# A change to a kernel

A Trainium2 kernel in Tile for eight cores. Each change is traced through the code before it is run; then its result is given, and at the end why.

## The inputs

From the reference program:

~~~python
kernel_name = 'mk_flamingo_gated_d1_seqx_r4_f8da83'
~~~

The reference program's inputs, by name, type and shape, before any split over the cores:

~~~text
x: bfloat16 [64, 128, 256]
ctx_1024: bfloat16 [64, 128, 256]
g_xattn: bfloat16 [1]
g_ffn: bfloat16 [1]
L0_ffn_w_router: bfloat16 [256, 16]
L0_ffn_b_router: bfloat16 [16]
L0_ffn_w1: bfloat16 [1024, 256]
L0_ffn_b1: bfloat16 [1024]
L0_ffn_w2: bfloat16 [256, 1024]
L0_ffn_b2: bfloat16 [256]
~~~

## The kernel

This version passes the check below.

~~~python
import numpy as np
from concourse import bass, mybir
from concourse.libnrt import get_dma_mask_from_physical, logical_to_physical_core_id, PhysicalAddress
BF = mybir.dt.bfloat16
F32 = mybir.dt.float32
ALU = mybir.AluOpType
AF = mybir.ActivationFunctionType
ENG = mybir.EngineType
NB, S, D, H, NH, NE = 8, 128, 256, 1024, 16, 16
NC = 8
BIG = -1.0e30
def input_shard_spec():
    sh = (("core_a", "core_b", "hbm"), None, None)
    return {"x": sh, "ctx_1024": sh}
def _consts(nc):
    import ml_dtypes
    ident = np.eye(128, dtype=np.float32)
    p = np.arange(128)
    par = np.stack([(p // 16) % 2 == 0, (p // 16) % 2 == 1], axis=1).astype(np.float32)
    ind = np.zeros((16, H), np.float32)
    for e in range(NE):
        ind[e, 64 * e:64 * (e + 1)] = 1.0
    return (
        nc.inline_tensor(ident.astype(ml_dtypes.bfloat16), "ident_c"),
        nc.inline_tensor(par, "par_c"),
        nc.inline_tensor(ind.astype(ml_dtypes.bfloat16), "ind_c"),
    )
def kernel(tc, ins, outs):
    nc = tc.nc
    out = outs[0]
    x_d, c_d = ins["x"], ins["ctx_1024"]
    ident_d, par_d, ind_d = _consts(nc)
    with (
        tc.sbuf_pool(name="const", bufs=1) as cp,
        tc.sbuf_pool(name="work", bufs=3) as wp,
        tc.sbuf_pool(name="pt", bufs=3) as ptp,
        tc.psum_pool(name="ps", bufs=2) as sp,
        tc.psum_pool(name="pm", bufs=1) as mp,
    ):
        ident = cp.tile([128, 128], BF, name="ident")
        par = cp.tile([128, 2], F32, name="par")
        ind = cp.tile([128, H], BF, name="ind")
        mks = [cp.tile([128, 128], BF, name=f"mk{i}") for i in range(3)]
        xt = [cp.tile([128, 2, D], BF, name=f"x{i}") for i in range(4)]
        vt = [cp.tile([128, 2, D + 16], BF, name=f"v{i}") for i in range(4)]
        w1n = cp.tile([128, 8, D], BF, name="w1n")
        w2n = cp.tile([128, 2, H], BF, name="w2n")
        wr = cp.tile([128, 2, NE], BF, name="wr")
        br = cp.tile([128, NE], BF, name="br")
        b2 = cp.tile([128, D], BF, name="b2")
        g = cp.tile([128, 2], BF, name="g")
        xv = x_d[:, :, :].rearrange("b s d -> s b d")
        cv = c_d[:, :, :].rearrange("b s d -> s b d")
        nc.gpsimd.memset(ind[:], 0.0)
        nc.sync.dma_start(out=xt[0][:, 0, :], in_=xv[:, 0, :])
        nc.sync.dma_start(out=ident[:], in_=ident_d[:, :])
        nc.sync.dma_start(out=vt[0][:, :, 0:D], in_=cv[:, 0:2, :])
        nc.sync.dma_start(out=par[:], in_=par_d[:, :])
        nc.sync.dma_start(out=xt[0][:, 1, :], in_=xv[:, 1, :])
        nc.sync.dma_start(out=w1n[:], in_=ins["L0_ffn_w1"][:, :].rearrange("(c p) d -> p c d", p=128))
        nc.sync.dma_start(out=xt[1][:], in_=xv[:, 2:4, :])
        nc.sync.dma_start(out=vt[1][:, :, 0:D], in_=cv[:, 2:4, :])
        nc.sync.dma_start(out=g[:, 0:1], in_=ins["g_xattn"][:].unsqueeze(0).to_broadcast([128, 1]))
        nc.sync.dma_start(out=g[:, 1:2], in_=ins["g_ffn"][:].unsqueeze(0).to_broadcast([128, 1]))
        nc.sync.dma_start(out=wr[:], in_=ins["L0_ffn_w_router"][:, :].rearrange("(c p) e -> p c e", p=128))
        nc.sync.dma_start(out=w2n[:], in_=ins["L0_ffn_w2"][:, :].rearrange("(c p) h -> p c h", p=128))
        nc.sync.dma_start(out=xt[2][:], in_=xv[:, 4:6, :])
        nc.sync.dma_start(out=br[:], in_=ins["L0_ffn_b_router"][:].unsqueeze(0).to_broadcast([128, NE]))
        nc.sync.dma_start(out=b2[:], in_=ins["L0_ffn_b2"][:].unsqueeze(0).to_broadcast([128, D]))
        nc.sync.dma_start(out=ind[1:17, :], in_=ind_d[:, :])
        nc.sync.dma_start(out=ind[0:1, :], in_=ins["L0_ffn_b1"][:].unsqueeze(0))
        nc.sync.dma_start(out=vt[2][:, :, 0:D], in_=cv[:, 4:6, :])
        nc.sync.dma_start(out=xt[3][:], in_=xv[:, 6:8, :])
        nc.sync.dma_start(out=vt[3][:, :, 0:D], in_=cv[:, 6:8, :])
        tg = cp.tile([128, 2], F32, name="tg")
        eps = cp.tile([128, 1], F32, name="eps")
        ones = cp.tile([128, 128], BF, name="ones")
        wrf = cp.tile([128, 2, NE], F32, name="wrf")
        wrh = cp.tile([128, 2, 2, NE], BF, name="wrh")
        w1T = cp.tile([128, 2, H], BF, name="w1T")
        w2T = cp.tile([128, 8, D], BF, name="w2T")
        recv = cp.tile([128, NC, NB, D], BF, name="recv")
        yo = [cp.tile([128, D], BF, name=f"yo{b}") for b in range(NB)]
        mv1 = [cp.tile([128, 2, 2], F32, name=f"mv1_{i}") for i in range(4)]
        nm1 = [cp.tile([128, 2], F32, name=f"nm1_{i}") for i in range(4)]
        rs1 = [cp.tile([128, 2], F32, name=f"rs1_{i}") for i in range(4)]
        xh = [cp.tile([128, D], BF, name=f"xh{b}") for b in range(NB)]
        bank = {"o": "a", "tx": "a", "lp": "a", "mT": "a", "hp0": "b", "tq": "b", "hp1": "c", "y": "d"}
        def mtile(name, tag=None):
            return mp.tile([128, 512], F32, name=name, tag=tag or bank[name])
        def mtile_bf(name, tag=None):
            return mp.tile([128, 1024], BF, name=name, tag=tag or bank[name])
        def X(b):
            return xt[b // 2][:, b % 2, :]
        def V(b):
            return vt[b // 2][:, b % 2, :]
        st = {}
        def ln1_stats_v(i, js=(0, 1)):
            for j in js:
                s6 = wp.tile([128, 6], F32, name="s6")
                nc.vector.bn_stats(s6[:], xt[i][:, j, :])
                nc.vector.bn_aggr(mv1[i][:, j, :], s6[:])
            w = slice(js[0], js[-1] + 1)
            nc.vector.tensor_scalar(nm1[i][:, w], mv1[i][:, w, 0], -1.0, None, ALU.mult)
        def ln1_stats_a(i, js=(0, 1)):
            w = slice(js[0], js[-1] + 1)
            nc.scalar.activation(rs1[i][:, w], mv1[i][:, w, 1], AF.Ln, bias=eps[:])
            nc.scalar.activation(rs1[i][:, w], rs1[i][:, w], AF.Exp, scale=-0.5)
        def ln1_stats(i, js=(0, 1)):
            ln1_stats_v(i, js)
            ln1_stats_a(i, js)
        def mvn(v):
            if ("mvn", v) not in st:
                st["mvn", v] = wp.tile([128, 2, 2], F32, name="mvn")
            return st["mvn", v]
        def ln1_next(b):
            s6 = wp.tile([128, 6], F32, name="s6")
            nc.vector.bn_stats(s6[:], X(b))
            yield
            mv = mvn(b - 4)
            nc.vector.bn_aggr(mv[:, 1, :], s6[:])
            yield
            nm = wp.tile([128, 1], F32, name="nmn")
            nc.vector.tensor_scalar(nm[:], mv[:, 1, 0:1], -1.0, None, ALU.mult)
            st["nm", b] = nm
            yield
        def ln1_apply(b, eng):
            i, j = b // 2, b % 2
            if b >= 4:
                eng.tensor_scalar(xh[b][:], X(b), st.pop(("nm", b))[:], st.pop(("rs", b))[:], ALU.add, ALU.mult)
                return
            eng.tensor_scalar(xh[b][:], X(b), nm1[i][:, j:j + 1], rs1[i][:, j:j + 1], ALU.add, ALU.mult)
        def T_pe(b):
            p = mtile_bf("tq")
            for c in range(2):
                nc.tensor.transpose(p[:, 128 * c:128 * c + 128], xh[b][:, 128 * c:128 * c + 128], ident[:])
            for c in range(2):
                nc.tensor.transpose(p[:, 256 + 128 * c:384 + 128 * c], V(b)[:, 128 * c:128 * c + 128], ident[:])
            st["tq", b] = p
        def T_ev(b):
            p = st.pop(("tq", b))
            kT = wp.tile([128, 2, 128], BF, name="kT")
            qT = wp.tile([128, 2, 2, 128], BF, name="qT")
            pq = p[:, 0:256].rearrange("p (c q) -> p c q", c=2)
            nc.vector.tensor_scalar(qT[:, :, 0, :], pq, par[:, 0:1], None, ALU.mult)
            yield
            nc.vector.tensor_scalar(qT[:, :, 1, :], pq, par[:, 1:2], None, ALU.mult)
            yield
            nc.vector.tensor_copy(kT[:], p[:, 256:512].rearrange("p (c q) -> p c q", c=2))
            st["qk", b] = (qT, kT)
            yield
        def S_pe(b):
            qT, kT = st.pop(("qk", b))
            ss = [sp.tile([128, 8, 128], F32, name="s") for _ in range(2)]
            for c in range(2):
                for t in range(2):
                    for g2 in range(2):
                        r = 32 * (2 * t + g2)
                        nc.tensor.matmul(
                            ss[t][:, 4 * g2 + 2 * c:4 * g2 + 2 * c + 2, :],
                            lhsT=kT[r:r + 32, c, :], rhs=qT[r:r + 32, c, :, :],
                            start=True, stop=True, tile_position=(r, 0))
            for t in range(2):
                st["s", b, t] = ss[t]
        def S_exp(b, t):
            P = ptp.tile([128, 8, 128], BF, name=f"P{t}")
            nc.scalar.activation(P[:], st.pop(("s", b, t))[:], AF.Exp, scale=0.25)
            st["P", b, t] = P
        def S_mask(b, t):
            P = st["P", b, t]
            nc.gpsimd.affine_select(out=P[:], in_=P[:], pattern=[[0, 8], [1, 128]], compare_op=ALU.is_ge,
                                    fill=0.0, base=0, channel_multiplier=-1)
        def PV_pe(b, t):
            if t == 0:
                st["o", b] = mtile("o")
            o = st["o", b]
            P = st.pop(("P", b, t))
            for i in range(8):
                g2, c, eo = (i >> 2) & 1, (i >> 1) & 1, i & 1
                h = 8 * c + 2 * (2 * t + g2) + eo
                rhs = V(b)[:, 16 * h:D + 16].rearrange("p (n d) -> p n d", d=16)[:, ::(16 - h), :]
                nc.tensor.matmul(o[:, 32 * h:32 * h + 32], lhsT=P[:, i, :], rhs=rhs, start=True, stop=True)
        def PV_ev(b):
            o = st.pop(("o", b))
            ov = o[:].rearrange("p (h n d) -> p h n d", h=16, n=2)
            a = wp.tile([128, D], BF, name="a")
            rd = wp.tile([128, 16, 1], F32, name="rd")
            nc.vector.reciprocal(rd[:], ov[:, :, 1, 0:1])
            yield
            nc.vector.scalar_tensor_tensor(a[:].rearrange("p (h d) -> p h d", h=16), ov[:, :, 0, :], tg[:, 0:1],
                                           rd[:].to_broadcast([128, 16, 16]), ALU.mult, ALU.mult)
            yield
            x1 = wp.tile([128, D], BF, name="x1")
            nc.vector.tensor_tensor(x1[:], a[:], X(b), ALU.add)
            st["x1", b] = [x1]
            yield
            s6 = wp.tile([128, 6], F32, name="s6f")
            mv = mvn(b)
            nc.vector.bn_stats(s6[:], x1[:])
            yield
            nc.vector.bn_aggr(mv[:, 0, :], s6[:])
            st["x1", b] += [mv]
            yield
            x1b = wp.tile([128, D], BF, name="x1b")
            nc.vector.tensor_tensor(x1b[:], x1[:], b2[:], ALU.add)
            st["x1b", b] = x1b
            yield
        def PV_rs(b):
            mv = st["x1", b][1]
            n = 2 if b + 4 < NB else 1
            lnv = wp.tile([128, 2], F32, name="lnv")
            rr = wp.tile([128, 2], F32, name="rr")
            r2g = wp.tile([128, 1], F32, name="r2g")
            mk = mks[b % 3]
            nc.scalar.activation(lnv[:, 0:n], mv[:, 0:n, 1], AF.Ln, bias=eps[:])
            nc.scalar.activation(rr[:, 0:n], lnv[:, 0:n], AF.Exp, scale=-0.5)
            r2 = rr[:, 0:1]
            if n == 2:
                st["rs", b + 4] = rr[:, 1:2]
            st["x1", b] += [r2, mk, r2g]
            yield
            nc.scalar.activation(mk[:, 0:1], lnv[:, 0:1], AF.Exp, scale=0.5)
            nc.scalar.activation(mk[:, 32:33], mv[:, 0, 0:1], AF.Copy)
            nc.scalar.activation(r2g[:], rr[:, 0:1], AF.Copy, scale=tg[:, 1:2])
            yield
        def X_pe(b):
            x1 = st["x1", b][0]
            p = mtile_bf("tx")
            for c in range(2):
                nc.tensor.transpose(p[:, 128 * c:128 * c + 128], x1[:, 128 * c:128 * c + 128], ident[:])
            st["tx", b] = p
        def X_ev(b):
            xT = wp.tile([128, 2, 128], BF, name="xT")
            nc.vector.tensor_copy(xT[:], st.pop(("tx", b))[:, 0:256].rearrange("p (c q) -> p c q", c=2))
            st["xT", b] = xT
        def R_pe(b):
            xT = st["xT", b]
            lp = mtile("lp")
            for c in range(2):
                for l in range(2):
                    nc.tensor.matmul(lp[:, 0:16], lhsT=xT[:, c, :], rhs=wrh[:, l, c, :], start=(c + l == 0),
                                     stop=(c + l == 2))
            st["lp", b] = lp
        def R_ev(b):
            _, _, r2, mk, _ = st["x1", b]
            lg = wp.tile([128, 16], F32, name="lg")
            nc.vector.scalar_tensor_tensor(lg[:], st.pop(("lp", b))[:, 0:16], r2, br[:], ALU.mult, ALU.add)
            yield
            m8 = wp.tile([128, 8], F32, name="m8")
            nc.vector.max(m8[:], lg[:])
            yield
            nc.vector.tensor_scalar(mk[:, 1:17], lg[:], m8[:, 3:4], BIG, ALU.is_lt, ALU.mult)
            yield
        def M_pe(b):
            p = mtile_bf("mT")
            nc.tensor.transpose(p[:, 0:128], st["x1", b][3][:], ident[:])
            st["mT", b] = p
        def M_ev(b):
            mT = wp.tile([128, 128], BF, name="mTs")
            nc.vector.tensor_copy(mT[:], st.pop(("mT", b))[:, 0:128])
            st["mTs", b] = mT
        def F1_pe(b, half):
            xT, mT = st["xT", b], st["mTs", b]
            hp = mtile(f"hp{half}")
            for jj in range(4):
                j = 4 * half + jj
                for c in range(2):
                    nc.tensor.matmul(hp[:, 128 * jj:128 * jj + 128], lhsT=w1T[:, c, 128 * j:128 * j + 128],
                                     rhs=xT[:, c, :], start=(c == 0), stop=False)
                nc.tensor.matmul(hp[:, 128 * jj:128 * jj + 128], lhsT=ind[:, 128 * j:128 * j + 128], rhs=mT[:],
                                 start=False, stop=True)
            st["hp", b, half] = hp
        def F1_ev(b, half):
            hT = wp.tile([128, 4, 128], BF, name=f"hT{half}")
            nc.scalar.activation(hT[:], st.pop(("hp", b, half))[:].rearrange("p (j q) -> p j q", j=4), AF.Relu)
            st["hT", b, half] = hT
        def F2_pe(b, half):
            if half == 0:
                st["y", b] = mtile("y")
            hT = st.pop(("hT", b, half))
            for jj in range(4):
                j = 4 * half + jj
                nc.tensor.matmul(st["y", b][:, 0:256], lhsT=hT[:, jj, :], rhs=w2T[:, j, :], start=(j == 0), stop=(j == 7))
        def F2_ev(b):
            _, _, _, _, r2g = st.pop(("x1", b))
            nc.vector.scalar_tensor_tensor(yo[b][:], st.pop(("y", b))[:, 0:256], r2g[:], st.pop(("x1b", b))[:], ALU.mult, ALU.add)
        def W1(c):
            p = mtile_bf("tw", "cd"[c])
            for j in range(8):
                nc.tensor.transpose(p[:, 128 * j:128 * j + 128], w1n[:, j, 128 * c:128 * c + 128], ident[:])
            nc.vector.tensor_copy(w1T[:, c, :], p[:])
        def W2(j2):
            p = mtile_bf("tw", "cd"[j2])
            for jj in range(4):
                j = 4 * j2 + jj
                for c in range(2):
                    nc.tensor.transpose(p[:, 256 * jj + 128 * c:256 * jj + 128 * c + 128],
                                        w2n[:, c, 128 * j:128 * j + 128], ident[:])
            nc.scalar.copy(w2T[:, 4 * j2:4 * j2 + 4, :], p[:].rearrange("p (j d) -> p j d", j=4))
        def WS():
            for k in range(2):
                p = mtile("ws", "cd"[k])
                for c in range(2):
                    nc.tensor.matmul(p[:], lhsT=ones[:], rhs=w1T[:, c, 512 * k:512 * k + 512], start=(c == 0),
                                     stop=(c == 1))
                nc.scalar.activation(ind[32:33, 512 * k:512 * k + 512], p[32:33, :], AF.Copy, scale=-256.0)
        def WR():
            p = mtile("wc", "a")
            for c in range(2):
                nc.tensor.matmul(p[:, 0:16], lhsT=ones[:], rhs=wr[:, c, :], start=(c == 0), stop=(c == 1))
            for c in range(2):
                nc.vector.tensor_tensor(wrf[:, c, :], wr[:, c, :], p[:, 0:16], ALU.subtract)
            nc.vector.tensor_copy(wrh[:, 0, :, :], wrf[:])
            nc.vector.tensor_tensor(wrh[:, 1, :, :], wrf[:], wrh[:, 0, :, :], ALU.subtract)
        def gates():
            nc.vector.tensor_scalar(tg[:], tg[:], 1.0, None, ALU.add)
            nc.vector.reciprocal(tg[:], tg[:])
            nc.vector.tensor_scalar(tg[:], tg[:], -2.0, 1.0, ALU.mult, ALU.add)
            nc.vector.tensor_scalar(b2[:], b2[:], tg[:, 1:2], None, ALU.mult)
        ovw = out[:, :, :].rearrange("(r b) s d -> s r b d", r=NC)
        phys = [logical_to_physical_core_id(n) for n in range(128)]
        def send(b):
            for arm in tc.SwitchCoreId([ENG.Pool, ENG.SP], n=128):
                r = arm.logical % 8
                root = phys[arm.logical - r]
                if r:
                    pa = PhysicalAddress.from_phys(root)
                    cc.remote_dma(recv[:, r, b, :], yo[b][:], remote_sem=cc.sems[b], pid=pa.pnc,
                                  routing_id=pa.rid, dma_engine_mask=get_dma_mask_from_physical(int(arm), root))
                else:
                    if b == 0:
                        cc.wait_entry_barrier(synchronizes=[])
                    nc.sync.dma_start(out=ovw[:, 0, b, :], in_=yo[b][:])
                    inc = sum(bin(get_dma_mask_from_physical(phys[arm.logical + q], root)).count("1")
                              for q in range(1, 8))
                    cc.wait_inc(cc.sems[b], inc, acquire=[recv[:, 1:8, b, :]])
                    nc.sync.dma_start(out=ovw[:, 1:8, b, :], in_=recv[:, 1:8, b, :])
        with tc.collective(replica_groups=[list(range(8))], shared_outs=[recv[:]], sems=NB) as cc:
            with tc.manual_schedule(engines={ENG.PE, ENG.Activation, ENG.DVE, ENG.Pool}):
                nc.vector.memset(eps[:], 1e-5)
                for m in mks:
                    nc.gpsimd.memset(m[:], 0.0)
                nc.vector.memset(ones[:], 1.0 / 256)
                nc.scalar.preload_act_table_set("natural_log_exp_and_others")
                for i in range(4):
                    nc.gpsimd.memset(vt[i][:, :, D:D + 16], 1.0)
                def go(g, n=9):
                    for _ in range(n):
                        if next(g, 1):
                            break
                ln1_stats(0, (0,))
                ln1_apply(0, nc.vector)
                ln1_stats(0, (1,))
                T_pe(0)
                go(T_ev(0))
                ln1_apply(1, nc.vector)
                S_pe(0)
                S_exp(0, 0)
                S_mask(0, 0)
                S_exp(0, 1)
                S_mask(0, 1)
                T_pe(1)
                ln1_stats_v(1)
                go(T_ev(1))
                ln1_stats_a(1)
                ln1_apply(2, nc.gpsimd)
                W1(0)
                S_pe(1)
                nc.scalar.activation(tg[:], g[:], AF.Exp, scale=2.0)
                S_exp(1, 0)
                S_mask(1, 0)
                S_exp(1, 1)
                ln1_apply(3, nc.gpsimd)
                S_mask(1, 1)
                gates()
                W1(1)
                PV_pe(0, 0)
                PV_pe(0, 1)
                pv = PV_ev(0)
                go(pv, 3)
                T_pe(2)
                te = T_ev(2)
                WR()
                W2(0)
                X_pe(0)
                go(te, 1)
                X_ev(0)
                go(te)
                S_pe(2)
                go(ln1_next(4))
                go(pv, 2)
                rs = PV_rs(0)
                go(rs, 1)
                R_pe(0)
                re = R_ev(0)
                S_exp(2, 0)
                S_mask(2, 0)
                go(re, 1)
                T_pe(3)
                te = T_ev(3)
                W2(1)
                go(rs, 1)
                S_exp(2, 1)
                go(te, 1)
                go(re, 1)
                go(te, 1)
                go(re, 1)
                go(te, 1)
                go(pv)
                WS()
                go(ln1_next(5))
                M_pe(0)
                M_ev(0)
                for v in range(1, NB + 1):
                    hv, hs, ht = v < NB, v + 2 < NB, v + 3 < NB
                    pv = te = re = rs = iter(())
                    if hv:
                        PV_pe(v, 0)
                        PV_pe(v, 1)
                        pv = PV_ev(v)
                    go(pv, 3)
                    F1_pe(v - 1, 0)
                    F1_ev(v - 1, 0)
                    if v + 3 < NB:
                        ln1_apply(v + 3, nc.gpsimd)
                    if v + 1 < NB:
                        S_mask(v + 1, 1)
                    if v >= 3:
                        send(v - 3)
                    if hs:
                        S_pe(v + 2)
                    if hv:
                        X_pe(v)
                        go(pv, 2)
                        X_ev(v)
                        rs = PV_rs(v)
                        go(rs, 1)
                    if v >= 2:
                        F2_ev(v - 2)
                    F1_pe(v - 1, 1)
                    F1_ev(v - 1, 1)
                    go(rs, 1)
                    if hv:
                        R_pe(v)
                        re = R_ev(v)
                    if hs:
                        S_exp(v + 2, 0)
                        S_mask(v + 2, 0)
                        S_exp(v + 2, 1)
                    if ht:
                        T_pe(v + 3)
                        te = T_ev(v + 3)
                    go(re, 1)
                    go(te, 1)
                    go(re, 1)
                    go(te, 1)
                    go(re, 1)
                    go(te, 1)
                    go(pv)
                    F2_pe(v - 1, 0)
                    F2_pe(v - 1, 1)
                    if hv:
                        M_pe(v)
                        M_ev(v)
                    if v + 5 < NB:
                        go(ln1_next(v + 5))
                F2_ev(NB - 1)
                send(NB - 2)
                send(NB - 1)
~~~

## The check

Each version is built for the chip and then run in the instruction-level simulator with its race detector on. The run must end, and the outputs must be finite and agree with the reference within bounds. A version can fail by a data race, a semaphore race, a deadlock, NaN or inf, wrong values, a read of memory that it has not written, or a refusal by the build. The simulator fills memory that was never written with NaN and refuses most reads of bytes that still belong to an earlier tile. Tile gives a tile its slot at its first write; tiles of one tag take their slots in the order in which the code first writes them, while other ready work may be reordered; a deadlock over slots is found when the kernel is built.

## Change 1, to the kernel above

~~~diff
--- before.py
+++ after.py
@@ -52,21 +52,22 @@
         xv = x_d[:, :, :].rearrange("b s d -> s b d")
         cv = c_d[:, :, :].rearrange("b s d -> s b d")
         nc.gpsimd.memset(ind[:], 0.0)
+        nc.scalar.preload_act_table_set("natural_log_exp_and_others")
         nc.sync.dma_start(out=xt[0][:, 0, :], in_=xv[:, 0, :])
         nc.sync.dma_start(out=ident[:], in_=ident_d[:, :])
         nc.sync.dma_start(out=vt[0][:, :, 0:D], in_=cv[:, 0:2, :])
         nc.sync.dma_start(out=par[:], in_=par_d[:, :])
         nc.sync.dma_start(out=xt[0][:, 1, :], in_=xv[:, 1, :])
+        nc.scalar.dma_start(out=wr[:], in_=ins["L0_ffn_w_router"][:, :].rearrange("(c p) e -> p c e", p=128))
         nc.sync.dma_start(out=w1n[:], in_=ins["L0_ffn_w1"][:, :].rearrange("(c p) d -> p c d", p=128))
+        nc.scalar.dma_start(out=g[:, 0:1], in_=ins["g_xattn"][:].unsqueeze(0).to_broadcast([128, 1]))
         nc.sync.dma_start(out=xt[1][:], in_=xv[:, 2:4, :])
+        nc.sync.dma_start(out=w2n[:], in_=ins["L0_ffn_w2"][:, :].rearrange("(c p) h -> p c h", p=128))
         nc.sync.dma_start(out=vt[1][:, :, 0:D], in_=cv[:, 2:4, :])
-        nc.sync.dma_start(out=g[:, 0:1], in_=ins["g_xattn"][:].unsqueeze(0).to_broadcast([128, 1]))
         nc.sync.dma_start(out=g[:, 1:2], in_=ins["g_ffn"][:].unsqueeze(0).to_broadcast([128, 1]))
-        nc.sync.dma_start(out=wr[:], in_=ins["L0_ffn_w_router"][:, :].rearrange("(c p) e -> p c e", p=128))
-        nc.sync.dma_start(out=w2n[:], in_=ins["L0_ffn_w2"][:, :].rearrange("(c p) h -> p c h", p=128))
+        nc.sync.dma_start(out=b2[:], in_=ins["L0_ffn_b2"][:].unsqueeze(0).to_broadcast([128, D]))
         nc.sync.dma_start(out=xt[2][:], in_=xv[:, 4:6, :])
         nc.sync.dma_start(out=br[:], in_=ins["L0_ffn_b_router"][:].unsqueeze(0).to_broadcast([128, NE]))
-        nc.sync.dma_start(out=b2[:], in_=ins["L0_ffn_b2"][:].unsqueeze(0).to_broadcast([128, D]))
         nc.sync.dma_start(out=ind[1:17, :], in_=ind_d[:, :])
         nc.sync.dma_start(out=ind[0:1, :], in_=ins["L0_ffn_b1"][:].unsqueeze(0))
         nc.sync.dma_start(out=vt[2][:, :, 0:D], in_=cv[:, 4:6, :])
@@ -85,7 +86,7 @@
         nm1 = [cp.tile([128, 2], F32, name=f"nm1_{i}") for i in range(4)]
         rs1 = [cp.tile([128, 2], F32, name=f"rs1_{i}") for i in range(4)]
         xh = [cp.tile([128, D], BF, name=f"xh{b}") for b in range(NB)]
-        bank = {"o": "a", "tx": "a", "lp": "a", "mT": "a", "hp0": "b", "tq": "b", "hp1": "c", "y": "d"}
+        bank = {"o": "a", "tx": "a", "lp": "a", "mT": "c", "hp0": "b", "tq": "b", "hp1": "c", "y": "d"}
         def mtile(name, tag=None):
             return mp.tile([128, 512], F32, name=name, tag=tag or bank[name])
         def mtile_bf(name, tag=None):
@@ -259,17 +260,18 @@
             mT = wp.tile([128, 128], BF, name="mTs")
             nc.vector.tensor_copy(mT[:], st.pop(("mT", b))[:, 0:128])
             st["mTs", b] = mT
-        def F1_pe(b, half):
+        def F1_pe(b, half, jjs=(0, 1, 2, 3)):
             xT, mT = st["xT", b], st["mTs", b]
-            hp = mtile(f"hp{half}")
-            for jj in range(4):
+            if jjs[0] == 0:
+                st["hp", b, half] = mtile(f"hp{half}")
+            hp = st["hp", b, half]
+            for jj in jjs:
                 j = 4 * half + jj
                 for c in range(2):
                     nc.tensor.matmul(hp[:, 128 * jj:128 * jj + 128], lhsT=w1T[:, c, 128 * j:128 * j + 128],
                                      rhs=xT[:, c, :], start=(c == 0), stop=False)
                 nc.tensor.matmul(hp[:, 128 * jj:128 * jj + 128], lhsT=ind[:, 128 * j:128 * j + 128], rhs=mT[:],
                                  start=False, stop=True)
-            st["hp", b, half] = hp
         def F1_ev(b, half):
             hT = wp.tile([128, 4, 128], BF, name=f"hT{half}")
             nc.scalar.activation(hT[:], st.pop(("hp", b, half))[:].rearrange("p (j q) -> p j q", j=4), AF.Relu)
@@ -290,22 +292,21 @@
                 nc.tensor.transpose(p[:, 128 * j:128 * j + 128], w1n[:, j, 128 * c:128 * c + 128], ident[:])
             nc.vector.tensor_copy(w1T[:, c, :], p[:])
         def W2(j2):
-            p = mtile_bf("tw", "cd"[j2])
+            p = mtile_bf("tw", "c")
             for jj in range(4):
                 j = 4 * j2 + jj
                 for c in range(2):
                     nc.tensor.transpose(p[:, 256 * jj + 128 * c:256 * jj + 128 * c + 128],
                                         w2n[:, c, 128 * j:128 * j + 128], ident[:])
             nc.scalar.copy(w2T[:, 4 * j2:4 * j2 + 4, :], p[:].rearrange("p (j d) -> p j d", j=4))
-        def WS():
-            for k in range(2):
-                p = mtile("ws", "cd"[k])
+        def WS(k):
+                p = mtile("ws", "d")
                 for c in range(2):
                     nc.tensor.matmul(p[:], lhsT=ones[:], rhs=w1T[:, c, 512 * k:512 * k + 512], start=(c == 0),
                                      stop=(c == 1))
                 nc.scalar.activation(ind[32:33, 512 * k:512 * k + 512], p[32:33, :], AF.Copy, scale=-256.0)
         def WR():
-            p = mtile("wc", "a")
+            p = mtile("wc", "d")
             for c in range(2):
                 nc.tensor.matmul(p[:, 0:16], lhsT=ones[:], rhs=wr[:, c, :], start=(c == 0), stop=(c == 1))
             for c in range(2):
@@ -341,7 +342,6 @@
                 for m in mks:
                     nc.gpsimd.memset(m[:], 0.0)
                 nc.vector.memset(ones[:], 1.0 / 256)
-                nc.scalar.preload_act_table_set("natural_log_exp_and_others")
                 for i in range(4):
                     nc.gpsimd.memset(vt[i][:, :, D:D + 16], 1.0)
                 def go(g, n=9):
@@ -376,17 +376,21 @@
                 W1(1)
                 PV_pe(0, 0)
                 PV_pe(0, 1)
+                WR()
                 pv = PV_ev(0)
-                go(pv, 3)
                 T_pe(2)
                 te = T_ev(2)
-                WR()
+                go(pv, 1)
+                go(te, 1)
+                go(pv, 1)
+                go(te, 1)
+                go(pv, 1)
+                go(te)
                 W2(0)
                 X_pe(0)
-                go(te, 1)
                 X_ev(0)
-                go(te)
                 S_pe(2)
+                WS(0)
                 go(ln1_next(4))
                 go(pv, 2)
                 rs = PV_rs(0)
@@ -407,7 +411,7 @@
                 go(re, 1)
                 go(te, 1)
                 go(pv)
-                WS()
+                WS(1)
                 go(ln1_next(5))
                 M_pe(0)
                 M_ev(0)
@@ -429,6 +433,9 @@
                         send(v - 3)
                     if hs:
                         S_pe(v + 2)
+                    F1_pe(v - 1, 1, (0, 1))
+                    if not hs:
+                        F1_pe(v - 1, 1, (2, 3))
                     if hv:
                         X_pe(v)
                         go(pv, 2)
@@ -437,7 +444,10 @@
                         go(rs, 1)
                     if v >= 2:
                         F2_ev(v - 2)
-                    F1_pe(v - 1, 1)
+                    if hs:
+                        F1_pe(v - 1, 1, (2, 3))
+                    else:
+                        F2_pe(v - 1, 0)
                     F1_ev(v - 1, 1)
                     go(rs, 1)
                     if hv:
@@ -457,7 +467,8 @@
                     go(re, 1)
                     go(te, 1)
                     go(pv)
-                    F2_pe(v - 1, 0)
+                    if hs:
+                        F2_pe(v - 1, 0)
                     F2_pe(v - 1, 1)
                     if hv:
                         M_pe(v)
~~~

### Trace

1. The hunks, in order.
- DMA block: `preload_act_table_set` moves up, before the loads; `wr` and `g[:, 0:1]` move from `nc.sync` to `nc.scalar`; `w2n` and `b2` move earlier on sync.
- `bank`: `mT` goes from tag a to tag c.
- `F1_pe` takes `jjs`; `st["hp", b, half]` is set when `jjs[0] == 0`.
- `W2` uses tag c for both halves; `WS(k)` does one half per call on tag d; `WR` moves from tag a to tag d.
- The old preload line inside the manual schedule is removed.
- Start-up: `WR()` precedes `PV_ev(0)`; `pv` and `te` steps interleave; `WS(0)` follows `S_pe(2)`; `WS(1)` replaces `WS()`.
- Loop: half 1 of F1 is split around `X_pe`; for v ≥ 6 it is whole, and `F2_pe(v - 1, 0)` moves up.

2. Does every load still happen, and before its readers? `wr`, `g` columns 0 and 1, `w2n` and `b2` are each loaded once, under the same names. First readers: `g` in the Exp to `tg`; `b2` in `gates()`; `wr` in `WR`; `w2n` in `W2(0)`. Tile derives these waits from tile accesses. The ACT-issued DMAs are plain copies without cast or transpose, and the Trainium skill's DMA page makes ACT an HWDGE issuer. Their destinations have no earlier writer, so the ACT queue holds no wait for data that could block it there. The two `g` writes hit different columns. Completion across queues is not ordered, but the Exp reads both columns and depends on both DMAs.

3. Can the moved preload lose the table? It touches no tile. The ACT functions used are Exp, Ln, Copy and Relu, as in the passing code, and the set named is the same. Its operand is unchanged; only its place ahead of the manual region differs. No data dependency crosses it.

4. PSUM space: `s` is 8·128·4 = 4096 B, two banks, times two slots = 4 banks. Tags a, b, c, d at 2048 B each make 4 more. Total 8, unchanged.

5. Tag a in first-write order: o(0), tx(0), lp(0), o(1), tx(1), lp(1). Does any writer wait on a reader placed behind it? tx(0) needs the reciprocal and `scalar_tensor_tensor` of `PV_ev(0)`. These are the first two `go(pv, 1)` steps, ahead of `X_pe(0)`. lp(0) needs `X_ev(0)`, also ahead. o(1) needs the first `R_ev(0)` step, run before the loop. No backward wait on this tag.

6. Tag d: W1(1), wc, ws(0), ws(1), y(0), y(1). wc waits on the W1(1) copy on DVE, which is earlier. ws(0) waits on the WR subtractions on DVE, which now stand before `PV_ev(0)`. ws(1) waits on the ACT Copy of ws(0). y(0), first written at v=1, waits on the ACT Copy of ws(1). Could DVE stall in WR on PE work that itself waits on later DVE work? PE order is PV(0,0), PV(0,1), the WR matmuls, `T_pe(2)`; the WR matmuls need `ones`, `wr` and the W1(1) copy only. That loop does not exist.

7. Tag c: W1(0), W2(0), W2(1), mT(0), hp1(0), mT(1), hp1(1). W2(0) waits on the DVE copy of W1(0). W2(1) waits on the ACT copy of W2(0). ACT runs that copy, the WS(0) Copy, the first `PV_rs(0)` step, `S_exp(2,0)`, then the W2(1) copy; each input has its PE or DVE producer ahead of `W2(1)` on PE. mT(0) waits on the W2(1) copy. hp1(0) at v=1 waits on `M_ev(0)`, before the loop. mT(1) waits on `F1_ev(0, 1)` on ACT, ahead of `M_pe(1)`. All of these point backwards in program order.

8. Start-up generators. `te` has three yields: two `go(te, 1)` and the final `go(te)` finish it, so `st["qk", 2]` exists before `S_pe(2)` pops it. `pv` gets three single steps, so `st["x1", 0]` exists before `X_pe(0)`. DVE order is recip, qT0, stt, qT1, x1 add, kT copy, then xT. T_pe(2) needs `xh[2]` from Pool and tq(1) released by `T_ev(1)`, both earlier. `S_pe(2)` needs both `s` slots freed by `S_exp(1,0)` and `S_exp(1,1)`, earlier on ACT.

9. Are `ind` row 32 and `wrh` written before use? WS(0) fills columns 0:512 and WS(1) columns 512:1024, each from the complete `w1T`. Both precede `F1_pe(0, 0)`. `WR` precedes `R_pe(0)`, so `wrh` is full.

10. Split F1, v=1 (hs true): call (0,1) creates hp1(0) and writes columns 0:256; `X_pe(1)` writes bank a; call (2,3) fetches the same tile and writes 256:512; then `F1_ev` reads all and pops. Does `start=True` at jj=2 harm jj=0,1? The Trainium skill's PSUM page says the flag clears bits over the bank, not data; groups 0 and 1 are already stopped, so their sums stand. Within each jj the three matmuls remain consecutive. v=3 is the same shape.

11. v=6 (hs false, hv true): (0,1) and (2,3) run together, then `X_pe(6)`, `X_ev(6)`, `F2_ev(4)`, then `F2_pe(5, 0)` creating y(5). It waits on `F2_ev(4)`, which needs y(4) finished at v=5. DVE reaches it after `X_ev(6)`, whose `X_pe(6)` is ahead of `F2_pe(5,0)` on PE. hT0(5) comes from `F1_ev(5, 0)`, already ahead on ACT. The later `if hs` skips, so half 0 runs once.

12. v=8: hv false. F1(7,0), all of F1(7,1), `F2_ev(6)`, `F2_pe(7,0)`, `F1_ev(7,1)`, `F2_pe(7,1)`, then `F2_ev(7)`. y(7) waits on `F2_ev(6)`. The bank d accumulation runs j=0..7 with start and stop only at the ends; the intervening PE work does not write bank d.

13. Sends: `yo[v-3]` is written by `F2_ev` in iteration v-1, before `send(v-3)`; untouched. Work-pool order: xT(v) is last read by F1(v,1) at v+1, within three slots.

14. Weighing: no fault was met. The riskiest new access is y(v-1) being opened early at v ≥ 6 on tag d, a possible slot cycle. It is closed by `F2_ev(v - 2)` standing above `F2_pe(v - 1, 0)`, with its own inputs earlier still. The forecast is a pass; the small remaining doubt is the preload outside the manual region.

Verdict before the run: it passes the check (chance of passing: 90 in 100).

### Result

The version passed the check.

## Why change 1 passed

A near version deadlocked:

~~~text
concourse.bass_interp.DeadlockException: Deadlock detected!
Tile wc_320 (needed by I-321, InstMatmult from kernel.py::311) is waiting for a slot of tag 'a' of pool 'pm' (bufs=1); all of that tag's slots are held by o_303.
If the tiles on a line above must be live at the same time, raise bufs= for their tag or give some of them another tag.
Core 0, ins I-322, InstMatmult from kernel.py::311 deadlocked waiting for instruction I-321, InstMatmult from kernel.py::311 to start in instruction I-322
Core 0, ins I-323, InstTensorTensor from kernel.py::313 deadlocked waiting for instruction I-322, InstMatmult from kernel.py::311 to complete in instruction I-323
[cut]
~~~

From that version to this one:

~~~diff
--- before.py
+++ after.py
@@ -307,5 +307,5 @@
                 nc.scalar.activation(ind[32:33, 512 * k:512 * k + 512], p[32:33, :], AF.Copy, scale=-256.0)
         def WR():
-            p = mtile("wc", "a")
+            p = mtile("wc", "d")
             for c in range(2):
                 nc.tensor.matmul(p[:, 0:16], lhsT=ones[:], rhs=wr[:, c, :], start=(c == 0), stop=(c == 1))
@@ -435,4 +435,6 @@
                         S_pe(v + 2)
                     F1_pe(v - 1, 1, (0, 1))
+                    if not hs:
+                        F1_pe(v - 1, 1, (2, 3))
                     if hv:
                         X_pe(v)
@@ -443,5 +445,8 @@
                     if v >= 2:
                         F2_ev(v - 2)
-                    F1_pe(v - 1, 1, (2, 3))
+                    if hs:
+                        F1_pe(v - 1, 1, (2, 3))
+                    else:
+                        F2_pe(v - 1, 0)
                     F1_ev(v - 1, 1)
                     go(rs, 1)
@@ -463,5 +468,6 @@
                     go(te, 1)
                     go(pv)
-                    F2_pe(v - 1, 0)
+                    if hs:
+                        F2_pe(v - 1, 0)
                     F2_pe(v - 1, 1)
                     if hv:
~~~

The change moves `WR()` ahead of `pv = PV_ev(0)`. At that point `st["o", 0]` holds the only slot of tag a, and its readers, the reciprocal and the `scalar_tensor_tensor` in `PV_ev(0)`, come later on DVE. The easiest break is therefore the slot that `wc` asks for.

The near version kept `p = mtile("wc", "a")`. Its message says that `wc_320` waits for tag 'a' of pool 'pm' (bufs=1), held by `o_303`; I-322 waits for I-321 to start, and I-323, an InstTensorTensor, waits for I-322. The printed part ends there. The code completes the cycle: the subtractions of `WR` stand on DVE before the reads that free `o`.

Here `p = mtile("wc", "d")` takes the bank whose previous tile is that of `W1(1)`, read by `nc.vector.tensor_copy(w1T[:, c, :], p[:])`, which stands earlier on DVE. So `wc` never needs `o` to be released. The rule comes from the message and the code: with one slot per tag under a manual order, the holder's last reader must not stand behind the next tile's work. The other hunks move F1 and F2 work for the last trips; the message names none of it.

On a chip. No chip run of this version is shown, and a pass in the simulator leaves that open.

The trace in hindsight. The forecast was right. Step 6 decided it: "wc waits on the W1(1) copy on DVE, which is earlier", and it asked whether DVE could stall in `WR`. Step 5 listed tag a without `wc`, but did not test the old tag against the new place.



For this check, the pass settles the doubt about the preload outside the manual region.

To carry over. When a block that opens a PSUM tile is moved earlier in a manually ordered kernel with one slot per tag, check that the last reader of the tile then holding that tag stands before the block on its engine.
